# A change to a kernel

A Trainium2 kernel in Tile. Each change is traced through the code before it is run; then its result is given, and at the end why.

## The inputs

From the reference program:

~~~python
kernel_name = 'mk_seq_postln_d4_jaxref_r8_66d21c'
~~~

The reference program's inputs, by name, type and shape:

~~~text
L0_attn_tokens: float32 [8, 256, 128]
L0_attn_norm_w: float32 [128]
L0_attn_a: float32 [16, 64, 64]
L0_attn_b: float32 [16, 8, 64]
L0_attn_c: float32 [16, 64, 8]
L0_attn_skip: float32 [16, 8]
L0_attn_w_out: float32 [128, 128]
L0_attn_b_out: float32 [128]
L0_ffn_router_w: float32 [8, 128]
L0_ffn_w1: float32 [8, 128, 256]
L0_ffn_w2: float32 [8, 256, 128]
L1_attn_latent_queries: float32 [1, 64, 16, 8]
L1_attn_W_k: float32 [128, 128]
L1_attn_W_v: float32 [128, 128]
L1_attn_W_g: float32 [1024, 128]
L1_attn_W_p: float32 [128, 128]
L1_ffn_gate_w: float32 [64, 128]
L1_ffn_gate_bias: float32 [64]
L1_ffn_eg_w: float32 [64, 64, 128]
L1_ffn_eu_w: float32 [64, 64, 128]
L1_ffn_ed_w: float32 [64, 128, 64]
L1_ffn_sg_w: float32 [128, 128]
L1_ffn_su_w: float32 [128, 128]
L1_ffn_sd_w: float32 [128, 128]
L2_attn_Wq: float32 [128, 128]
L2_attn_Wk: float32 [128, 128]
L2_attn_Wv: float32 [128, 256]
L2_attn_Wg: float32 [128, 256]
L2_attn_Wgk: float32 [128, 4]
L2_attn_bgk: float32 [4]
L2_attn_Wo: float32 [256, 128]
L2_attn_gnorm_w: float32 [64]
L2_ffn_router_w: float32 [160, 128]
L2_ffn_expert_bias: float32 [160]
L2_ffn_w_gate: float32 [160, 64, 128]
L2_ffn_w_down: float32 [160, 128, 64]
L2_ffn_w_gate_shared: float32 [64, 128]
L2_ffn_w_down_shared: float32 [128, 64]
L3_attn_ln1_w: float32 [6, 128]
L3_attn_ln1_b: float32 [6, 128]
L3_attn_wq: float32 [6, 128, 128]
L3_attn_wk: float32 [6, 128, 128]
L3_attn_wv: float32 [6, 128, 128]
L3_attn_wo: float32 [6, 128, 128]
L3_attn_bo: float32 [6, 128]
L3_attn_ln2_w: float32 [6, 128]
L3_attn_ln2_b: float32 [6, 128]
L3_attn_w1: float32 [6, 128, 512]
L3_attn_w2: float32 [6, 512, 128]
L3_ffn_router_prob: float32 [4, 256, 4]
L3_ffn_norm_w: float32 [128]
L3_ffn_norm_b: float32 [128]
L3_ffn_q_w: float32 [128, 128]
L3_ffn_q_b: float32 [128]
L3_ffn_k_w: float32 [128, 128]
L3_ffn_k_b: float32 [128]
L3_ffn_v_w: float32 [128, 128]
L3_ffn_v_b: float32 [128]
L3_ffn_o_w: float32 [128, 128]
L3_ffn_o_b: float32 [128]
~~~

## The kernel

This version passes the check below. Parts that the changes do not touch are left out, as marked.

~~~python
from contextlib import ExitStack
import numpy as np
import concourse.bass as bass
import concourse.tile as tile
from concourse import mybir
from concourse.masks import make_identity
from concourse._compat import with_exitstack
F32 = mybir.dt.float32
I32 = mybir.dt.int32
U32 = mybir.dt.uint32
AF = mybir.ActivationFunctionType
ALU = mybir.AluOpType
AX = mybir.AxisListType
P = 128
B, T, D = 8, 256, 128
NT = B * T
NG = 4
GT = NT // NG
HT = NT // 2
TILE, BLOCK = 64, 8
EXPERTS, TOP = 160, 8
NEG = -1.0e30
class Lane:
    def __init__(self, tc, ctx, i):
        self.i = i
        self.small = ctx.enter_context(tc.tile_pool(name=f"small{i}", bufs=3))
        self.ps = ctx.enter_context(tc.tile_pool(name=f"ps_{i}", bufs=2, space=bass.MemoryType.PSUM))
        self.work = None
@with_exitstack
def tile_post_ln_blocks(ctx: ExitStack, tc: tile.TileContext, I, out: bass.AP):
    nc = tc.nc
    V, S, G, PE = nc.vector, nc.scalar, nc.gpsimd, nc.tensor
    const = ctx.enter_context(tc.tile_pool(name="const", bufs=1))
    lanes = [Lane(tc, ctx, i) for i in range(2)]
    norms = [ctx.enter_context(tc.tile_pool(name=f"norm{g}", bufs=2)) for g in range(NG)]
    xs = [ctx.enter_context(tc.tile_pool(name=f"xs{g}", bufs=2)) for g in range(NG)]
    dram = ctx.enter_context(tc.tile_pool(name="dram", bufs=1, space=bass.MemoryType.DRAM))
    def bank(pool):
        return pool.tile([P, 512], F32, tag=pool.name, name=pool.name)
    def quarters(t):
        return t.rearrange("p (a b) -> p a b", b=P)
    def load(pool, key, tag=None, by=None):
        ap = I[key]
        t = pool.tile(list(ap.shape), F32, tag=tag or key, name=tag or key)
        (by or nc.sync).dma_start(out=t, in_=ap)
        return t
    def load_row(pool, key):
        n = I[key].shape[1]
        t = pool.tile([P, n], F32, tag=key, name=key)
        nc.sync.dma_start(out=t, in_=I[key].partition_broadcast(P))
        return t
    ident = const.tile([P, P], F32, tag="ident", name="ident")
    make_identity(nc, ident)
    magic = const.tile([P, 16], U32, tag="magic", name="magic")
    V.memset(magic, 0x5F3759E0)
    ones = const.tile([P, 160], F32, tag="ones", name="ones")
    V.memset(ones, 1.0)
    def bc_last(ap, n):
        return ap.unsqueeze(len(ap.shape)).to_broadcast(list(ap.shape) + [n])
    def inv_sqrt(pool, var, n, eps, scale=1.0):
        def t(tag, dt=F32):
            return pool.tile([P, n], dt, tag=f"{tag}{n}", name=tag)
# ... lines 63 to 77 left out
    def normalize(g, dst, src, eps=1e-5):
        st = norms[g].tile([P, 4, 6], F32, tag="bn_st", name="bn_st")
        mv = norms[g].tile([P, 4, 2], F32, tag="bn_mv", name="bn_mv")
        for j in range(4):
            V.bn_stats(st[:, j, :], src[:, j, :])
            V.bn_aggr(mv[:, j, :], st[:, j, :])
        if roots[g]:
            r = norms[g].tile([P, 4], F32, tag="rs_y4", name="rs_y")
            i = S.activation(r, mv[:, :, 1], AF.Ln, bias=small_one[0]).ins
            behind(i, tables[0], "the tables have both functions")
            S.activation(r, r, AF.Exp, scale=-0.5)
        else:
            r = inv_sqrt(norms[g], mv[:, :, 1], 4, eps)
        off = norms[g].tile([P, 2], F32, tag="bn_off", name="bn_off")
        V.scalar_tensor_tensor(off, mv[:, 2:, 0], -1.0, r[:, 2:], ALU.mult, ALU.mult)
        for j in range(2):
            S.activation(
                dst[:, 2 + j, :], src[:, 2 + j, :], AF.Identity, bias=off[:, j : j + 1], scale=r[:, 2 + j : 3 + j]
            )
        for j in range(2):
            V.tensor_scalar(
                dst[:, j, :], src[:, j, :], mv[:, j, 0:1], r[:, j : j + 1], ALU.subtract, ALU.mult
            )
    def transpose4(src, pool):
        ps = quarters(bank(pool))
        for j in range(4):
            PE.transpose(ps[:, j, :], src[:, j, :], ident)
        return ps
    x, xT = [None] * NG, [None] * NG
    acc = [None] * NG
    def tokens(g, src):
        t = xs[g].tile([P, 4, D], F32, tag="x", name="x")
        normalize(g, t, src)
        return t
    def transposed(ln, g, src):
        t = xtp[g].tile([P, GT], F32, tag="xT", name="xT")
        S.copy(quarters(t), transpose4(src, ln.ps))
        return t
    def mixed(ln, g, src):
        x[g] = tokens(g, src)
        xT[g] = transposed(ln, g, x[g])
    def close(ln, g):
        y = xs[g].tile([P, GT], F32, tag="x", name="y")
        V.tensor_tensor(y, acc[g], xT[g], ALU.add)
        x[g] = tokens(g, transpose4(quarters(y), ln.ps))
        xT[g] = transposed(ln, g, x[g])
    def l0_attn(x):
        TB = 16
        cols = [slice(32 * c, 32 * c + 32) for c in range(4)]
        sides = [slice(0, 64), slice(64, 128)]
        with ExitStack() as es:
            wp = es.enter_context(tc.tile_pool(name="l0w", bufs=1))
            wk = es.enter_context(tc.tile_pool(name="l0k", bufs=2))
# ... lines 131 to 139 left out
            xnT = wp.tile([P, T // 2, 2, B], F32, tag="xnT", name="xnT")
            xd = wp.tile([P, T // 2, 2, 2, B], F32, tag="xd", name="xd")
            outsT = wp.tile([P, B, T], F32, tag="outsT", name="outsT")
            states = []
            for h in range(2):
                states.append([])
                for k in range(2):
                    t = wp.tile([P, TB * 4 * 32 + 8], F32, tag=f"st{h}{k}", name=f"st{h}{k}")
# ... lines 148 to 150 left out
            def scaled(m):
                ms = wk.tile([P, NG, 2], F32, tag="ms", name="ms")
                sq = wk.tile([P, D], F32, tag="sq1", name="sq")
                for g in range(NG):
                    for h in range(2):
# ... lines 156 to 158 left out
                        else:
                            i = V.scalar_tensor_tensor(
                                sq, xj, 1.0, xj, ALU.mult, ALU.mult, accum_out=ms[:, g, h : h + 1]
                            ).ins
                            behind(i, spread[-1], "the first half of the tokens goes ahead")
                r = inv_sqrt(wk, ms.rearrange("p g h -> p (g h)"), 2 * NG, 1e-4, 1.0 / D)
                xs = wk.tile([P, 2 * NG, D], F32, tag="xs", name="xs")
# ... lines 166 to 168 left out
            def spread_out(m, k, ps, fast):
                ts, bs = slice(m * P // 2, (m + 1) * P // 2), slice(4 * k, 4 * k + 4)
                src = ps.rearrange("p i (b u) -> p b u i", u=2)
                for u in range(2):
                    for e in range(2):
                        scale, to = normd[:, 2 * u + e : 2 * u + e + 1], xd[:, ts, u, e, bs]
                        if fast and e == 0:
                            S.activation(to, src[:, :, u, :], AF.Copy, scale=scale)
                        else:
                            spread.append(V.tensor_scalar(to, src[:, :, u, :], scale, None, ALU.mult).ins)
            def scan_norm(m, k, ps):
                ts, bs = slice(m * P // 2, (m + 1) * P // 2), slice(4 * k, 4 * k + 4)
                src = ps.rearrange("p i (b u) -> p b u i", u=2)
                for u in range(2):
                    V.tensor_scalar(xnT[:, ts, u, bs], src[:, :, u, :], normw, None, ALU.mult)
            def busy(n, after):
                ps = bank(lanes[1].ps)
                for _ in range(n):
                    i = PE.matmul(
                        ps, lhsT=ones[:, :P], rhs=ones[:, :P].unsqueeze(1).to_broadcast([P, 4, P]),
                        start=True, stop=True, skip_group_check=True,
                    ).ins
                    if after is not None:
                        behind(i, after, "between two stages of the preparation")
                return i
# ... lines 194 to 206 left out
            ps_m = es.enter_context(tc.tile_pool(name="ps_s", bufs=4, space=bass.MemoryType.PSUM))
            HB = TB // 2
            def inputs(n):
# ... lines 210 to 213 left out
                def product(u, h, s, c):
                    return PE.matmul(
                        us[h][sides[c], :, u, s, :, c, :],
                        lhsT=b_sb[:, u, 4 * h + 2 * s + c, :],
                        rhs=xd[:, n // 2 : (n + HB) // 2, u, :, :],
                        start=(u == 0 and s == 0),
                        stop=False,
                        skip_group_check=True,
                    )
# ... lines 223 to 227 left out
            def outputs(blk):
# ... lines 229 to 234 left out
                def product(u, k, q):
                    return PE.matmul(
                        pm[cols[q], u],
                        lhsT=c_sb[:, u, 2 * q + k, :],
                        rhs=st[q // 2][:, :, u, 2 * (q % 2) + k, :, 1, :],
                        start=(u == 0 and k == 0),
                        stop=(u == 1 and k == 1),
                        skip_group_check=True,
                    )
                def finish():
                    for u in range(2):
                        o = outsT[:, :, blk * TB : (blk + 1) * TB].rearrange("p b (t u) -> p t u b", u=2)[:, :, u]
                        V.scalar_tensor_tensor(o, xnT[:, ts, u], skip, pm[:, u, :, 0], ALU.mult, ALU.add)
                        V.tensor_tensor(o, pm[:, u, :, 1], o, ALU.add)
# ... lines 249 to 255 left out
            def in_turn(m):
                nonlocal last
                if last is not None:
                    behind(m.ins, last, "steps in turn")
                last = m.ins
            outs, finish, ended = [], None, [[], []]
            prev = [states[h][1][:, (TB - 1) * 128 :] for h in range(2)]
            for n in range(T):
                t, blk = n % TB, n // TB
                if TB + 8 <= n < TB + 16:
# ... lines 266 to 269 left out
                    if i == 3:
                        spread_out(1, k, halves[k], False)
                        scan_norm(1, k, halves[k])
                if t == 0 and blk:
                    outs, finish = outputs(blk - 1)
                if n % HB == 0:
# ... lines 276 to 278 left out
                for h in range(2):
# ... lines 280 to 296 left out
                    if t == 0 and blk > 1:
                        tc.add_manual_dep(
# ... lines 299 to 309 left out
                    for f in more:
                        in_turn(f())
                    if finish and not outs:
                        finish()
                        finish = None
# ... lines 315 to 318 left out
            for g in range(NG):
                xb = wk.tile([P, 4, D], F32, tag="sq", name="xb")
                i = V.scalar_tensor_tensor(
                    xb, x[g], 2.0, bout.unsqueeze(1).to_broadcast([P, 4, D]), ALU.mult, ALU.add
                ).ins
                behind(i, spread[-1], "what the scan waits for goes first")
                ps = quarters(bank(lanes[g % 2].ps))
                for j in range(4):
# ... lines 327 to 336 left out
    def experts(half, name, units, func, comb_d, rows, gated=False, shared=None, also=None):
# ... lines 338 to 341 left out
        def down(w, h, g, begin, end):
            PE.matmul(acc[g], lhsT=w, rhs=h, start=begin, stop=end, skip_group_check=True)
        def run(u, wg, wu, wd, bc, begin, end):
            for i, g in enumerate(half):
                pg = bank(ps_m)
                PE.matmul(pg, lhsT=wg, rhs=xT[g], start=True, stop=True)
                h = mp.tile([P, GT], F32, tag="h", name="h", bufs=4)
# ... lines 349 to 361 left out
        for u in range(units):
            c = u % chunk
            if c == 0:
                w = []
                for part in ("g", "u", "d") if gated else ("g", "d"):
                    t = mp.tile([P, chunk, P], F32, tag="w" + part, name="w" + part)
                    nc.sync.dma_start(out=t, in_=I[f"{name}_w{part}"][:, u : u + chunk, :])
                    w.append(t)
            if rows(u) != have:
                have = rows(u)
                bc = mp.tile([P, HT], F32, tag="bc", name="bc")
                n = P // len(have)
                for i, e in enumerate(have):
                    nc.sync.dma_start(
                        out=bc[i * n : (i + 1) * n, :], in_=comb_d[e : e + 1, :].partition_broadcast(n)
                    )
            run(
                u, w[0][:, c, :], w[1][:, c, :] if gated else None, w[-1][:, c, :], bc,
                u == 0, u == units - 1 and shared is None,
            )
        if shared is not None:
            run(units, *shared, None, False, True)
        while todo:
            down(*todo.pop(0))
    def l0_experts(half):
        experts(half, "F0", 16, AF.Gelu, comb0[half[0] // 2], lambda u: [u // 2], also=clear)
    def l1_experts(half):
        experts(half, "F1", 32, AF.Silu, comb1[half[0] // 2], lambda u: [2 * u, 2 * u + 1], True, shared1, clear_further)
    def clear(h, u, i, after):
        n = places // (4 * P)
        at = u * 2 + i
        for b in range(at * n // 32, (at + 1) * n // 32):
            blank(placed[h], b, after)
    def clear_further(h, u, i, after):
        if i == 0 and u % 2 == 1 and own_blocks + u // 2 < blocks:
            blank(made[h], own_blocks + u // 2, after)
    def blank(rows, b, after):
        ld = nc.sync.dma_start(
            out=rows[b * 4 * P : (b + 1) * 4 * P, :].rearrange("(p c) d -> p c d", c=4),
            in_=zero.unsqueeze(1).to_broadcast([P, 4, D]),
        ).ins
        tc.add_manual_dep(
            ld, after.name, mybir.DependencyInfo(mybir.DependencyClass.Sync, mybir.DependencyReason.DATA),
            reason="behind the scan",
        )
    def to_dram(ln, g, comb_d, cg, n):
        ps = bank(ln.ps)
        for j in range(4):
            PE.transpose(ps[:n, j * P : (j + 1) * P], cg[:, j, :], ident)
        ct = ln.route.tile([P, GT], F32, tag="ct", name="ct")[:n]
        S.copy(ct, ps[:n])
        nc.sync.dma_start(out=comb_d[g // 2][:, (g % 2) * GT : (g % 2 + 1) * GT], in_=ct)
# ... lines 414 to 423 left out
    def behind(ins, other, why):
        tc.add_manual_dep(
            ins, other.name, mybir.DependencyInfo(mybir.DependencyClass.NoSync, mybir.DependencyReason.DATA), reason=why
        )
    def pause(after, fills=3, columns=176):
        for _ in range(fills):
            after, last = G.memset(idle[:, :columns], 0.0).ins, after
            behind(after, last, "a rest between transfers")
        rest[0] = after
    def ranks(ln, g, sel, cg, rk, part):
# ... lines 434 to 447 left out
        PE.matmul(pc, lhsT=ones[:, :P], rhs=part[:, 2, :], start=True, stop=True)
        cnt = pp.tile([P, EXPERTS], F32, tag=f"cnt{g % 2}", name="cnt")
        V.tensor_copy(cnt, pc)
        upto[g], count[g] = rk, cnt
    def plan(half):
        n = EXPERTS
        def t(tag, dt=F32):
            return pp.tile([P, n], dt, tag=tag, name=tag)
        c0, c1 = (count[g] for g in half)
        whole, size, end, jump = t("whole", U32), t("size"), t("end"), t("jump")
        V.tensor_tensor(size, c0, c1, ALU.add)
        V.tensor_scalar(size, size, TILE - 1.0, TILE - 1.0, ALU.add, ALU.max)
        V.tensor_copy(whole, size)
        V.tensor_scalar(whole, whole, 0xFFFFFFFF - (TILE - 1), None, ALU.bitwise_and)
        V.tensor_scalar(size, whole, -float(TILE), 0.0, ALU.add, ALU.max)
        V.tensor_tensor_scan(end, ones, size, 0.0, ALU.mult, ALU.add)
        et = pp.tile([P, 1], F32, tag="et", name="et")
        own = t("own_c")
        V.scalar_tensor_tensor(own, end, tile_at, ones, ALU.is_le, ALU.mult, accum_out=et)
        pe = bank(lanes[0].ps)[:1, :P]
        PE.transpose(pe, et, ident)
        ei = pp.tile([1, P], I32, tag="ei", name="ei", bufs=2)
        V.tensor_copy(ei, pe)
        V.tensor_tensor(end, end, size, ALU.subtract)
        V.scalar_tensor_tensor(jump, end, TILE * (n - 1.0), first_at, ALU.add, ALU.subtract)
        placing[half[0] // 2] = []
        tile_of[half[0] // 2] = ei
        for g, c in zip(half, (None, c0)):
            place(lanes[g % 2], g, c, jump)
    def place(ln, g, before, jump):
        n, k, h = EXPERTS, TOP, g // 2
        at = upto[g]
# ... lines 480 to 488 left out
        p8 = ln.pick.tile([P, 4, 8], F32, tag="p8", name="p8")
        for j in range(4):
            V.max(out=p8[:, j, :], in_=at[:, j, :])
        p, q, rw = (ln.pick.tile([P, 4, k], U32, tag=f"pl{i}", name=f"pl{i}") for i in range(3))
# ... lines 493 to 513 left out
    def shares(ln, g):
        n, k = EXPERTS, TOP
        at, p8 = placed_at[g]
        w8 = ln.pick.tile([P, 4, 8], F32, tag="w8", name="w8")
        junk = ln.pick.tile([P, n], F32, tag="junk", name="junk", bufs=1)
        for h in range(2):
            pa = bank(ln.ps)[:, : 2 * n].rearrange("p (a b) -> p a b", b=n)
            S.copy(pa, at[:, 2 * h : 2 * h + 2, :])
            for i in range(2):
                j = 2 * h + i
                for c in range(k):
                    V.scalar_tensor_tensor(
                        junk, pa[:, i, :], p8[:, j, c : c + 1], weight[g][:, j, :], ALU.is_equal, ALU.mult,
                        accum_out=w8[:, j, c : c + 1],
                    )
        share[g] = w8
    def shared(ln, g):
        wg, wd = shared2
        m = wd.shape[0]
        h_ = silu2(ln.pick, m, bank(ln.ps), wg, xT[g])
        py = quarters(bank(ln.ps))
        for j in range(4):
            PE.matmul(py[:, j, :], lhsT=h_[:, j * P : (j + 1) * P], rhs=wd, start=True, stop=True)
        y = xs[g].tile([P, 4, D], F32, tag="x", name="yb")
        V.scalar_tensor_tensor(y, py, 0.5, x[g], ALU.mult, ALU.add)
        sums[g] = y
    def silu2(pool, m, ps, w, src):
        ps = ps[:m]
        PE.matmul(ps, lhsT=w, rhs=src, start=True, stop=True)
        t = pool.tile([P, GT], F32, tag="sh", name="sh", bufs=1)[:m]
        S.activation(t, ps, AF.Tanh, scale=0.5)
        V.scalar_tensor_tensor(t, t, 1.0, ps, ALU.add, ALU.mult)
        return t
    def routed_experts(half):
        hf = half[0] // 2
        n = TILE
        for blk in range(blocks):
# ... lines 551 to 573 left out
            for i in placing[hf]:
                tc.add_manual_dep(
# ... lines 576 to 594 left out
            xg = sp.tile([P, GT], F32, tag="xg", name="xg")
# ... lines 596 to 611 left out
            ob = sp.tile([P, 4, D], F32, tag="ob", name="ob")
            S.copy(ob, po)
            S.dma_start(out=made[hf][rows, :].rearrange("(p c) d -> p c d", c=4), in_=ob, cond=used)
    def gather(ln, g):
        y = sums[g]
        for j in range(4):
            got = gp.tile([P, 8, D], F32, tag="got", name="got")
# ... lines 619 to 629 left out
    def top_k(ln, dst, vals, work, n, k):
        m8 = ln.small.tile([P, 8], F32, tag="m8", name="m8")
        w2 = ln.pick.tile([P, 168], F32, tag="m_rep", name="m_rep", bufs=2)[:, : n + 8 - k]
        V.max(out=m8, in_=work)
        if k < 8:
            V.memset(m8[:, k:], NEG)
        V.match_replace(out=w2, in_to_replace=m8, in_values=work, imm_value=2.0 * NEG)
        V.tensor_tensor(dst, vals, w2[:, :n], ALU.not_equal)
        return m8
    def logits_of(ln, g, w, n):
        ps = bank(ln.ps)[:, : 4 * n].rearrange("p (a b) -> p a b", b=n)
        for j in range(4):
            PE.matmul(ps[:, j, :], lhsT=xT[g][:, j * P : (j + 1) * P], rhs=w, start=True, stop=True)
        return ps
    def route_tile(ln, n, tag):
        return ln.route.tile([P, 264], F32, tag=tag, name=tag)[:, : 4 * n].rearrange("p (a b) -> p a b", b=n)
    def parts(ln, tag, *sizes):
        t = ln.work.tile([P, sum(4 * n for n in sizes)], F32, tag=tag, name=tag)
        at, out = 0, []
        for n in sizes:
            out.append(t[:, at : at + 4 * n].rearrange("p (a b) -> p a b", b=n))
            at += 4 * n
        return out
    def divide(ln, sel, n, eps, scale):
        sm = ln.small.tile([P, 4], F32, tag="sm", name="sm")
        V.tensor_reduce(sm, sel, AX.X, ALU.add)
        if eps:
            V.tensor_scalar(sm, sm, eps, None, ALU.add)
        V.reciprocal(sm, sm)
        if scale != 1.0:
            V.tensor_scalar(sm, sm, scale, None, ALU.mult)
        V.tensor_tensor(sel, sel, bc_last(sm, n), ALU.mult)
    def l0_route(ln, g):
        lg, sel, ex = route_tile(ln, 14, "r1"), route_tile(ln, 8, "r2"), route_tile(ln, 8, "r3")
        ps = logits_of(ln, g, router0, 8)
        V.memset(lg[:, :, 8:], NEG)
        V.tensor_copy(lg[:, :, :8], ps)
        for j in range(4):
            m8 = top_k(ln, sel[:, j, :], lg[:, j, :8], lg[:, j, :], 8, 2)
            V.tensor_scalar(ex[:, j, :], lg[:, j, :8], m8[:, 0:1], None, ALU.subtract)
        S.activation(ex, ex, AF.Exp)
        V.tensor_tensor(ex, ex, sel, ALU.mult)
        divide(ln, ex, 8, 0.0, 1.0)
        to_dram(ln, g, comb0, ex, 8)
    def l1_route(ln, g):
# ... lines 675 to 677 left out
        gs = ln.small.tile([P, 4, 12], F32, tag="gs", name="gs")
        V.memset(gs[:, :, 8:], NEG)
        V.tensor_reduce(gs[:, :, :8], sc.rearrange("p a (g e) -> p a g e", e=8), AX.X, ALU.max)
        gm = ln.small.tile([P, 4, 8], F32, tag="gm", name="gm")
# ... lines 682 to 694 left out
        to_dram(ln, g, comb1, sel, 64)
    def l2_route(ln, g):
        pr, sel, rk = parts(ln, "zb", 160, 160, 160)
        for h in range(2):
# ... lines 699 to 714 left out
    def l1_attn(es):
        H, L = 16, 64
        sc = 1.0 / np.sqrt(8.0)
        cols = [slice(32 * c, 32 * c + 32) for c in range(4)]
        wp = es.enter_context(tc.tile_pool(name="a1w", bufs=1))
        for ln in lanes:
            ln.work = es.enter_context(tc.tile_pool(name=f"a1k{ln.i}", bufs=1))
# ... lines 722 to 725 left out
        def run(ln, g):
            wk = ln.work
            kT = wk.tile([P, 4, L], F32, tag="kT", name="kT")
            vs = wk.tile([P, 2, D], F32, tag="vs", name="vs")
            pT = wk.tile([P, 2, 8, P], F32, tag="pT", name="pT")
            xa = wk.tile([P, 4, L], F32, tag="xa", name="xa")
# ... lines 732 to 735 left out
            t = wk.tile([P, 4, L], F32, tag="rope", name="rope")
# ... lines 737 to 748 left out
            for jj in range(4):
# ... lines 750 to 753 left out
                s = wk.tile([P, 8, L], F32, tag="s", name="s", bufs=2)
# ... lines 755 to 757 left out
                m = ln.small.tile([P, 8], F32, tag="m", name="m")
# ... lines 759 to 761 left out
                z = ln.small.tile([P, 8], F32, tag="z", name="z")
# ... lines 763 to 770 left out
            xb = wk.tile([P, 4, D], F32, tag="s", bufs=2, name="xb")
            wT = wk.tile([P, GT], F32, tag="s", bufs=2, name="wT")
            for b in range(2):
                at = wk.tile([P, 8, 32], F32, tag="at", name="at")
# ... lines 775 to 778 left out
                gT = wk.tile([P, 8, T], F32, tag="gT", name="gT")
                for h in range(2):
                    i = 2 * b + h
                    gs = wk.tile([P, H, L], F32, tag="gs", name="gs", bufs=2)
                    m = ln.small.tile([P, H], F32, tag="gm", name="gm")
# ... lines 784 to 793 left out
                    z = ln.small.tile([P, H], F32, tag="gz", name="gz")
# ... lines 795 to 814 left out
            mixed(ln, g, xb)
        return run
    def l2_attn(es):
        H, DK, DV = 4, 32, 64
        wp = es.enter_context(tc.tile_pool(name="a2w", bufs=1))
        for ln in lanes:
            ln.work = es.enter_context(tc.tile_pool(name=f"a2k{ln.i}", bufs=1))
        wq, wkk, wvg, wgk, wo = (load(wp, "A2_" + k) for k in ("wq", "wk", "wvg", "wgk", "wo"))
        bgk, gnorm = load_row(wp, "A2_bgk"), load(wp, "A2_gnorm")
        V.tensor_scalar(wo, wo, gnorm, 0.5, ALU.mult, ALU.mult)
        tri, cmask, heads = load(wp, "A2_tri"), load(wp, "A2_mask"), load(wp, "A2_heads")
        def run(ln, g):
            wk, small = ln.work, ln.small
            qT = wk.tile([P, GT], F32, tag="qT", name="qT")
            kT = wk.tile([P, H, GT], F32, tag="zb", name="kT")
            z = small.tile([P, 4, H], F32, tag="z", name="z")
            V.tensor_tensor(
                z, logits_of(ln, g, wgk, H), bgk.unsqueeze(1).to_broadcast([P, 4, H]), ALU.add
            )
            e = small.tile([P, 4, H], F32, tag="e", name="e")
            S.activation(e, z, AF.Abs)
            S.activation(e, e, AF.Exp, scale=-1.0)
            S.activation(e, e, AF.Ln, bias=1.0)
            V.tensor_scalar(z, z, 0.0, None, ALU.min)
            V.tensor_tensor(z, z, e, ALU.subtract)
            V.tensor_scalar(z, z, 1.0 / 16.0, None, ALU.mult)
            pc = bank(ln.ps)[:, : 4 * H].rearrange("p (a b) -> p a b", b=H)
            for b in range(2):
                PE.matmul(pc[:, 2 * b, :], lhsT=tri[:, :P], rhs=z[:, 2 * b, :], start=True, stop=True)
                PE.matmul(pc[:, 2 * b + 1, :], lhsT=tri[:, P:], rhs=z[:, 2 * b, :], start=True, stop=False)
                PE.matmul(pc[:, 2 * b + 1, :], lhsT=tri[:, :P], rhs=z[:, 2 * b + 1, :], start=False, stop=True)
            ncum = small.tile([P, 4, H], F32, tag="ncum", name="ncum")
            V.tensor_scalar(ncum, pc, -1.0, None, ALU.mult)
            ps = bank(ln.ps)
            PE.matmul(ps, lhsT=wq, rhs=xT[g], start=True, stop=True)
            S.activation(qT, ps, AF.Copy, scale=DK**-0.5)
            ps = bank(ln.ps)
            PE.matmul(ps, lhsT=wkk, rhs=xT[g], start=True, stop=True)
            for h in range(H):
                S.activation(kT[:, h, :], ps, AF.Copy, scale=heads[:, h : h + 1])
            vs = wk.tile([P, 4, H * DV], F32, tag="vs", name="vs")
            gw = wk.tile([P, 4, H, DV], F32, tag="gw", name="gw")
            for j in range(4):
                ps = bank(ln.ps)
                PE.matmul(ps, lhsT=xT[g][:, j * P : (j + 1) * P], rhs=wvg, start=True, stop=True)
                V.tensor_copy(vs[:, j, :], ps[:, :256])
                pg = ps[:, 256:].rearrange("p (h d) -> p h d", d=DV)
                S.activation(gw[:, j, :, :], pg, AF.Tanh, scale=0.5)
                V.scalar_tensor_tensor(gw[:, j, :, :], gw[:, j, :, :], 1.0, pg, ALU.add, ALU.mult)
            xb = wk.tile([P, 4, D], F32, tag="xb", name="xb")
            oTs = []
            for b in range(2):
                c0, c1 = b * T, b * T + P
                decs = []
                for h in range(H):
                    pd = bank(ln.ps)
                    z0, z1 = (z[:, 2 * b + i, h : h + 1].to_broadcast([P, P]) for i in range(2))
                    PE.matmul(pd[:, :T], lhsT=z0, rhs=tri, start=True, stop=False)
                    PE.matmul(pd[:, P:T], lhsT=z1, rhs=tri[:, :P], start=False, stop=True)
                    dec = wk.tile([P, 3 * P], F32, tag="dec", name="dec", bufs=5)
                    V.scalar_tensor_tensor(
                        dec[:, :T], pd[:, :T], ncum[:, 2 * b, h : h + 1], cmask, ALU.add, ALU.add
                    )
                    V.scalar_tensor_tensor(
                        dec[:, T:], pd[:, P:T], ncum[:, 2 * b + 1, h : h + 1], cmask[:, :P], ALU.add, ALU.add
                    )
                    S.activation(dec, dec, AF.Exp)
                    ps = bank(ln.ps)
                    PE.matmul(ps[:, :T], lhsT=kT[:, h, c0:c1], rhs=qT[:, c0 : c0 + T], start=True, stop=True)
                    PE.matmul(ps[:, T : 3 * P], lhsT=kT[:, h, c1 : c1 + P], rhs=qT[:, c1 : c1 + P], start=True, stop=True)
                    V.tensor_tensor(dec, dec, ps[:, : 3 * P], ALU.mult)
                    decs.append(dec)
                po = bank(ln.ps)
                for h, dec in enumerate(decs):
                    hv = slice(h * DV, (h + 1) * DV)
                    o0, o1 = po[:, h * DV : (h + 1) * DV], po[:, 256 + h * DV : 256 + (h + 1) * DV]
                    PE.matmul(o0, lhsT=dec[:, :P], rhs=vs[:, 2 * b, hv], start=True, stop=True)
                    PE.matmul(o1, lhsT=dec[:, P:T], rhs=vs[:, 2 * b, hv], start=True, stop=False)
                    PE.matmul(o1, lhsT=dec[:, T:], rhs=vs[:, 2 * b + 1, hv], start=False, stop=True)
                o = wk.tile([P, 8, DV], F32, tag="o", name="o", bufs=2)
                po = po.rearrange("p (a d) -> p a d", d=DV)
                S.activation(o, po, AF.Square)
                ms = small.tile([P, 8], F32, tag="ms", name="ms")
                V.tensor_reduce(ms, o, AX.X, ALU.add)
                r = inv_sqrt(small, ms, 8, 1e-5, 1.0 / DV)
                V.tensor_tensor(o, po, bc_last(r, DV), ALU.mult)
                V.tensor_tensor(o, o, gw[:, 2 * b : 2 * b + 2, :, :].rearrange("p a h d -> p (a h) d"), ALU.mult)
                oT = wk.tile([P, 4, P], F32, tag="oT", name="oT", bufs=2)
                S.copy(oT, transpose4(o.rearrange("p (k h) d -> p k (h d)", h=2), ln.ps))
                oTs.append(oT)
            py = quarters(bank(ln.ps))
            for b in range(2):
                for t in range(2):
                    for k in range(2):
                        PE.matmul(
                            py[:, 2 * b + t, :], lhsT=oTs[b][:, 2 * t + k, :], rhs=wo[:, k, :],
                            start=(k == 0), stop=(k == 1),
                        )
            V.tensor_tensor(xb, py, x[g], ALU.add)
            mixed(ln, g, xb)
        return run
    def l3_attn(es):
        H, DH, DEPTH = 8, 16, 6
        wp = es.enter_context(tc.tile_pool(name="a3w", bufs=1))
        w = [[load(wp, f"A3_{k}{i}") for k in ("wqv", "wk", "wo", "w1", "w2")] for i in range(DEPTH)]
        lnp = {k: load(wp, "A3_" + k) for k in ("ln1_w", "ln1_b", "ln2_w", "ln2_b")}
        hmask = load(wp, "A3_hmask")
        bo = load_row(wp, "A3_bo")
        small_one[0] = wp.tile([P, 1], F32, tag="eps", name="eps")
        V.memset(small_one[0], 1e-5)
        def normed(ln, g, src, k, i):
            zn = ln.work.tile([P, 4, D], F32, tag="zn", name="zn")
            normalize(g, zn, src)
            if g >= 2 and i >= 2:
                ps = bank(ln.ps)
                for _ in range(2):
                    PE.matmul(ps, lhsT=src[:, 0, :], rhs=src.rearrange("p j d -> p (j d)"), start=True, stop=True)
            t = ln.work.tile([P, GT], F32, tag="nT", name="nT")
            S.activation(
                quarters(t), transpose4(zn, ln.ps), AF.Identity,
                bias=lnp[k + "_b"][:, i : i + 1], scale=lnp[k + "_w"][:, i : i + 1],
            )
            return t
        def layer(ln, g, y, i, wqv, wkk, wo, w1, w2):
            wk, small = ln.work, ln.small
            nT = normed(ln, g, y, "ln1", i)
            qs = wk.tile([P, 4 * H, DH], F32, tag="qs", name="qs")
            vs = wk.tile([P, 4, D], F32, tag="vs", name="vs")
            for hf in range(2):
                ps = bank(ln.ps).rearrange("p (s j d) -> p s j d", s=2, j=2)
                for j in range(2):
                    c = (2 * hf + j) * P
                    PE.matmul(ps[:, :, j, :], lhsT=nT[:, c : c + P], rhs=wqv, start=True, stop=True)
                qp = ps[:, 0, :, :].rearrange("p j (h d) -> p (j h) d", d=DH)
                qh = qs[:, 2 * H * hf : 2 * H * (hf + 1), :]
                m = small.tile([P, 2 * H], F32, tag="qm", name="qm")
                V.tensor_reduce(m, qp, AX.X, ALU.max)
                V.tensor_tensor(qh, qp, bc_last(m, DH), ALU.subtract)
                S.copy(vs[:, 2 * hf : 2 * hf + 2, :], ps[:, 1, :, :])
            S.activation(qs, qs, AF.Exp)
            z = small.tile([P, 4 * H], F32, tag="qz", name="qz")
            V.tensor_reduce(z, qs, AX.X, ALU.add)
            V.reciprocal(z, z)
            V.tensor_tensor(qs, qs, bc_last(z, DH), ALU.mult)
            pk = bank(ln.ps)
            PE.matmul(pk, lhsT=wkk, rhs=nT, start=True, stop=True)
            ek = wk.tile([P, 2, T], F32, tag="ek", name="ek")
            nm = small.tile([P, 2], F32, tag="nm", name="nm")
            kz = small.tile([P, 2], F32, tag="kz", name="kz")
            V.tensor_reduce(nm, pk.rearrange("p (b t) -> p b t", b=2), AX.X, ALU.max, negate=True)
            for b in range(2):
                S.activation(
                    ek[:, b, :], pk[:, b * T : (b + 1) * T], AF.Exp, bias=nm[:, b : b + 1],
                    accum_out=kz[:, b : b + 1],
                )
            V.reciprocal(kz, kz)
            ks = wk.tile([P, 4, D], F32, tag="ks", name="ks")
            S.copy(ks, transpose4(ek.rearrange("p b (t c) -> p (b t) c", c=P), ln.ps))
            qT = wk.tile([P, GT], F32, tag="qT", name="qT")
            S.copy(quarters(qT), transpose4(qs.rearrange("p (j h) d -> p j (h d)", h=H), ln.ps))
            pc = quarters(bank(ln.ps))
            cx = wk.tile([P, 2, D], F32, tag="cx", name="cx")
            for b in range(2):
                for t in range(2):
                    PE.matmul(
                        pc[:, b, :], lhsT=ks[:, 2 * b + t, :], rhs=vs[:, 2 * b + t, :],
                        start=(t == 0), stop=(t == 1),
                    )
                V.scalar_tensor_tensor(cx[:, b, :], pc[:, b, :], kz[:, b : b + 1], hmask, ALU.mult, ALU.mult)
            pa = bank(ln.ps)
            for b in range(2):
                PE.matmul(
                    pa[:, b * T : (b + 1) * T], lhsT=cx[:, b, :], rhs=qT[:, b * T : (b + 1) * T],
                    start=True, stop=True,
                )
            aT = wk.tile([P, GT], F32, tag="zn", name="aT")
            S.copy(aT, pa)
            po = quarters(bank(ln.ps))
            for j in range(4):
                PE.matmul(po[:, j, :], lhsT=aT[:, j * P : (j + 1) * P], rhs=wo, start=True, stop=True)
            y1 = wk.tile([P, 4, D], F32, tag="y1", name="y1")
            V.tensor_tensor(y1, y, bo[:, i * D : (i + 1) * D].unsqueeze(1).to_broadcast([P, 4, D]), ALU.add)
            V.tensor_tensor(y1, po, y1, ALU.add)
            nT = normed(ln, g, y1, "ln2", i)
            hT = wk.tile([P, 4, GT], F32, tag="hT", name="hT")
            for f in range(4):
                ph = bank(ln.ps)
                PE.matmul(ph, lhsT=w1[:, f * P : (f + 1) * P], rhs=nT, start=True, stop=True)
                S.activation(hT[:, f, :], ph, AF.Copy, scale=0.01)
                V.tensor_tensor(hT[:, f, :], ph, hT[:, f, :], ALU.max)
            po = quarters(bank(ln.ps))
            for j in range(4):
                for f in range(4):
                    PE.matmul(
                        po[:, j, :], lhsT=hT[:, f, j * P : (j + 1) * P], rhs=w2[:, f, :],
                        start=(f == 0), stop=(f == 3),
                    )
            y2 = wk.tile([P, 4, D], F32, tag="y2", name="y2")
            V.tensor_tensor(y2, po, y1, ALU.add)
            return y2
        def run(half):
            for g in half:
                lanes[g].work = es.enter_context(tc.tile_pool(name=f"a3k{g}", bufs=1))
            return lambda: layers(half)
        def layers(half):
            y = {g: x[g] for g in half}
            for i in range(DEPTH):
                for g in half:
                    roots[g] = g >= 2 or i >= 2
                    y[g] = layer(lanes[g], g, y[g], i, *w[i])
            for g in half:
                ln = lanes[g]
                xb = ln.work.tile([P, 4, D], F32, tag="zn", name="xb")
                V.tensor_tensor(xb, y[g], x[g], ALU.add)
                x[g] = tokens(g, xb)
        return run
    def l3_ffn(es):
        H, DH, SEG = 8, 16, 64
        width = [D >> e for e in range(4)]
        sc = D**-0.5
        wp = es.enter_context(tc.tile_pool(name="f3w", bufs=1))
        wq, wkk, wv, wo, nw, nb, qb, kb, first, strip = (
            load(wp, "F3_" + k) for k in ("q", "k", "v", "o", "norm_w", "norm_b", "qb", "kb", "first", "strip")
        )
        vb = load_row(wp, "F3_vb")
        for ln in lanes[:2]:
            ln.vals = wp.tile([P, 4, H, 32], F32, tag=f"vs{ln.i}", name=f"vs{ln.i}")
            G.memset(ln.vals, 1.0)
            ln.maxima = wp.tile([P, 2, 2, 2, 4, 32], F32, tag=f"mx{ln.i}", name=f"mx{ln.i}")
            G.memset(ln.maxima, 0.0)
            lanes[ln.i + 2].vals, lanes[ln.i + 2].maxima = ln.vals, ln.maxima
        ob = wp.tile([P, 2, D], F32, tag="ob", name="ob")
# ... lines 1047 to 1052 left out
        def run(ln, g, banks):
            wk = ln.work
            turn = [0]
            def score():
                turn[0] += 1
                return bank(banks[turn[0] % len(banks)])
            zn = wk.tile([P, 4, D], F32, tag="zn", name="zn")
            normalize(g, zn, x[g])
            nT = wk.tile([P, GT], F32, tag="nT", name="nT")
# ... lines 1062 to 1069 left out
            qk = wk.tile([P, 2, 2, GT], F32, tag="hT", name="qk")
            q = qk[:, 0]
            k = qk[:, 1], wp.tile([P, 2, GT], F32, tag=f"k{g % 2}", name="k")
# ... lines 1073 to 1093 left out
            at = wk.tile([P, 4, D], F32, tag="qs", name="at")
            strips = [(j, j % 2, slice(64 * (j // 2), 64 * (j // 2) + 64)) for j in (0, 2, 1, 3)]
            oT = [None]
            def maxima(b, i):
                bs, c = slice(b * T, (b + 1) * T), b * T + i * P
                mx = ln.maxima[:, b]
                ps = [score().rearrange("p (r c) -> p r c", r=2) for _ in strips]
                for r in range(2):
                    for j, o, hp in strips:
                        PE.matmul(ps[j][:, r, :], lhsT=q[hp, r, c : c + P], rhs=k[o][hp, r, bs], start=True, stop=True)
                for j in range(4):
                    V.tensor_reduce(mx[:, i, :, j, DH], ps[j], AX.X, ALU.max, negate=True)
            def shifted(b):
                pm = transpose4(ln.maxima[:, b].rearrange("p i r j c -> p (i r) (j c)"), ln.ps)
                for i in range(2):
                    qi = q[:, :, b * T + i * P : b * T + i * P + P]
                    V.tensor_tensor(qi, pm[:, 2 * i : 2 * i + 2, :], qi, ALU.add)
                oT[0] = wk.tile([P, 2, T], F32, tag="ek", name="oT")
            def values(b, r):
# ... lines 1113 to 1119 left out
                for j in range(4):
                    ex = wk.tile([P, 2, T], F32, tag=("vs", "ks", "qT", "y2")[j], name="ex")
# ... lines 1122 to 1124 left out
            def summed(b, r, exps):
                po = bank(ln.ps)[:, :T]
                for t in range(2):
                    for j in range(4):
                        PE.matmul(
                            po[32 * j : 32 * j + 32, :], lhsT=vs[:, 2 * b + t, 4 * r + j, :],
                            rhs=exps[j][:, t, :], start=(t == 0), stop=(t == 1), skip_group_check=True,
                        )
                S.copy(oT[0][:, r, :], po)
            def divided(b):
                pz = transpose4(oT[0].rearrange("p r (i c) -> p (r i) c", c=P), ln.ps)
                pz = pz.rearrange("p (r i) (j c) -> p r i j c", r=2, c=32)
                z = ln.small.tile([P, 2, 2, 4], F32, tag="qz", name="z")
                V.reciprocal(z, pz[:, :, :, :, DH])
                for r in range(2):
                    V.tensor_tensor(
                        at[:, 2 * b : 2 * b + 2, 64 * r : 64 * r + 64].rearrange("p i (j d) -> p i j d", d=DH),
                        pz[:, r, :, :, :DH], bc_last(z[:, r, :, :], DH), ALU.mult,
                    )
            maxima(0, 0)
            maxima(0, 1)
            shifted(0)
            for r in range(2):
                exps = values(0, r)
                maxima(1, r)
                summed(0, r, exps)
            divided(0)
            shifted(1)
            for r in range(2):
                summed(1, r, values(1, r))
            divided(1)
            aT = wk.tile([P, 4, P], F32, tag="nT", name="aT")
            pt = transpose4(at, ln.ps).rearrange("p (b j) (s c) -> p b j s c", b=2, s=2)
            at4 = aT.rearrange("p (b j) (s c) -> p b j s c", b=2, s=2)
            for e in range(4):
                to, src, keep = at4[:, :, e // 2, e % 2, :], pt[:, :, e // 2, e % 2, :], first[:, e : e + 1]
                if e % 2:
                    V.tensor_scalar(to, src, keep, None, ALU.mult)
                else:
                    S.activation(to, src, AF.Copy, scale=keep)
            py = quarters(bank(ln.ps))
            xb = wk.tile([P, 4, D], F32, tag="y1", name="xb")
            for t in range(2):
                xt = x[g].rearrange("p (b t) d -> p b t d", t=2)[:, :, t, :]
                xbt = xb.rearrange("p (b t) d -> p b t d", t=2)[:, :, t, :]
                pyt = py.rearrange("p (b t) d -> p b t d", t=2)[:, :, t, :]
                V.scalar_tensor_tensor(
                    xbt, xt, 2.0, ob[:, t, :].unsqueeze(1).to_broadcast([P, 2, D]), ALU.mult, ALU.add
                )
                for b in range(2):
                    PE.matmul(pyt[:, b, :], lhsT=aT[:, 2 * b + t, :], rhs=wo, start=True, stop=True)
                for s in range(2):
                    m, sp = width[2 * t + s], slice(s * SEG, (s + 1) * SEG)
                    V.tensor_tensor(xbt[sp, :, :m], pyt[sp, :, :m], xbt[sp, :, :m], ALU.add)
            xn = tokens(g, xb)
            nc.sync.dma_start(out=out[g * GT : (g + 1) * GT, :].rearrange("(j p) d -> p j d", p=P), in_=xn)
        return run
    first, second = (0, 1), (2, 3)
    def stage(run, route, half):
        for g in half:
            ln = lanes[g % 2]
            close(ln, g)
            run(ln, g)
            route(ln, g)
    def gathers(half):
        for g in half:
            gather(lanes[g % 2], g)
    with ExitStack() as moe:
        mw = moe.enter_context(tc.tile_pool(name="moe_s", bufs=1, side="right"))
        pp = moe.enter_context(tc.tile_pool(name="plan", bufs=1, side="right"))
        xtp = [moe.enter_context(tc.tile_pool(name=f"xtp{g}", bufs=1, side="right")) for g in range(NG)]
        for ln in lanes:
            ln.pick = moe.enter_context(tc.tile_pool(name=f"pick{ln.i}", bufs=2, side="right"))
        first_at = mw.tile([P, EXPERTS], F32, tag="first_at", name="first_at")
        G.iota(first_at, pattern=[[TILE, EXPERTS]], base=0, channel_multiplier=0, allow_small_or_imprecise_dtypes=True)
        comb0 = [dram.tile([8, HT], F32, tag=f"comb0{h}", name=f"comb0{h}") for h in range(2)]
        comb1 = [dram.tile([64, HT], F32, tag=f"comb1{h}", name=f"comb1{h}") for h in range(2)]
        idle = mw.tile([P, 176], F32, tag="idle", name="idle")
        x0 = []
        with ExitStack() as es:
            xp = es.enter_context(tc.tile_pool(name="x0", bufs=NG))
            for g in range(NG):
                x0.append(xp.tile([P, 4, D], F32, tag="x0", name="x0"))
                (nc.sync if g < 2 else S).dma_start(
                    out=x0[g], in_=I["x"][g * GT : (g + 1) * GT, :].rearrange("(j p) d -> p j d", p=P)
                )
            zero = mw.tile([P, D], F32, tag="zero", name="zero")
            G.memset(zero, 0.0)
            l0_attn(x0)
            router0, router1, router2 = (load(mw, k) for k in ("F0_router", "F1_gate_w", "F2_router"))
            upper, tile_at = load(mw, "upper"), load(mw, "tile_at")
            bias1, bias2 = load_row(mw, "F1_gate_bias"), load_row(mw, "F2_bias")
            shared1 = tuple(load(mw, k) for k in ("F1_sg", "F1_su", "F1_sd"))
            shared2 = load(mw, "F2_sg"), load(mw, "F2_sd")
        placed = [dram.tile([places, D], F32, tag=f"placed{h}", name=f"placed{h}") for h in range(2)]
        made = [dram.tile([places, D], F32, tag=f"made{h}", name=f"made{h}") for h in range(2)]
        ps_m, ps_o = (
            moe.enter_context(tc.tile_pool(name=k, bufs=2, space=bass.MemoryType.PSUM)) for k in ("ps_m", "ps_o")
        )
        sp = moe.enter_context(tc.tile_pool(name="sp", bufs=2, side="right"))
        for i in range(2):
            weights2.append(sp.tile([P, BLOCK * 3 * TILE], F32, tag=f"w{i}", name="w", bufs=1))
            rows2.append(sp.tile([P, 4, D], F32, tag=f"xb{i}", name="xb", bufs=1))
            G.memset(weights2[i], 0.0)
        gp = moe.enter_context(tc.tile_pool(name="got", bufs=2, side="right"))
        es = moe.enter_context(ExitStack())
        with ExitStack() as dense:
            mp = dense.enter_context(tc.tile_pool(name="moe", bufs=2, side="right"))
            for ln in lanes:
                ln.route = dense.enter_context(tc.tile_pool(name=f"route{ln.i}", bufs=1, side="right"))
            for g in range(NG):
                l0_route(lanes[g % 2], g)
            l0_experts(first)
            run = l1_attn(es)
            stage(run, l1_route, first)
            l0_experts(second)
            stage(run, l1_route, second)
            l1_experts(first)
            es.close()
            run = l2_attn(es)
            stage(run, l2_route, first)
            plan(first)
            l1_experts(second)
        routed_experts(first)
        for g in first:
            shares(lanes[g % 2], g)
        stage(run, l2_route, second)
        plan(second)
        gathers(first)
        es.close()
        layers = l3_attn(ctx)
        run = layers(first)
        routed_experts(second)
        for g in second:
            shares(lanes[g % 2], g)
        tables[0] = S.preload_act_table_set("natural_log_exp_and_others").ins
        for i in tangents:
            behind(tables[0], i, "behind the last tangent")
        gathers(second)
    lanes += [Lane(tc, ctx, i) for i in (2, 3)]
    last = l3_ffn(ctx)
    run()
    for g in first:
        last(lanes[g], g, [lanes[0].ps, lanes[1].ps])
    layers(second)()
    for g in second:
        last(lanes[g], g, [lanes[g].ps, lanes[g % 2].ps])
def _layout(d):
    a = {k: np.asarray(v) for k, v in d.items()}
    f = np.float32
    o = {"x": a["L0_attn_tokens"].reshape(NT, D)}
    stacks = [
        [[4 * q + h for h in pair] for q in range(4) for pair in order]
        for order in (((0, 1), (2, 3)), ((0, 2), (1, 3)))
    ]
    za = np.zeros((2, 64, 2, 8, 64), f)
    zb = np.zeros((16, 8, 2, 8, 64), f)
    zc = np.zeros((2, 64, 2, 8, 4, 8), f)
    zd = np.zeros((16, 8, 2, 2), f)
    for u in range(2):
        for i, stack in enumerate(stacks[u]):
            for e, h in enumerate(stack):
                za[e, :, u, i, :] = a["L0_attn_a"][h]
                zb[h, :, u, i, :] = a["L0_attn_b"][h]
                zc[e, :, 1 - u, i, h % 4, :] = a["L0_attn_c"][h]
                zd[h, :, u, e] = a["L0_attn_norm_w"].reshape(16, 8)[h]
    o["L0_a"] = za.reshape(P, 2, 8, 64)
    o["L0_b"] = zb.reshape(P, 2, 8, 64)
    o["L0_c"] = zc.reshape(P, 2, 8, 32)
    o["L0_norm_d"] = zd.reshape(P, 4)
    o["L0_norm_w"] = a["L0_attn_norm_w"].reshape(P, 1)
    o["L0_skip"] = a["L0_attn_skip"].reshape(P, 1)
    o["L0_w_outT"] = a["L0_attn_w_out"].T
    o["L0_b_out"] = a["L0_attn_b_out"].reshape(1, D)
    def rows_of(w):
        return w.reshape(-1, P, w.shape[-1]).transpose(1, 0, 2)
    o["F0_router"] = a["L0_ffn_router_w"].T
    o["F0_wg"] = a["L0_ffn_w1"].transpose(1, 0, 2).reshape(P, 16, P)
    o["F0_wd"] = rows_of(a["L0_ffn_w2"].reshape(-1, D))
    wk = a["L1_attn_W_k"]
    o["A1_wk"] = wk.T
    o["A1_wks"] = wk.reshape(64, 2, D)[:, ::-1].reshape(D, D).T
    o["A1_wv"], o["A1_wg"], o["A1_wp"] = (a["L1_attn_W_" + k].T for k in "vgp")
    z = np.zeros((16, 8, 8, 2, 64), f)
    for h in range(16):
        z[h, :, h // 2, h % 2, :] = a["L1_attn_latent_queries"][0, :, h, :].T
    o["A1_q"] = z.reshape(P, 8, P)
    inv = f(1.0) / f(10000.0) ** (np.arange(0, 8, 2, dtype=f) / f(8))
    pos = (128 * np.arange(2)[:, None] + np.arange(64)[None]).astype(f)
    ang = pos[None] * inv[(np.arange(P) % 8) // 2][:, None, None]
    o["A1_cos"] = np.cos(ang).astype(f)
    o["A1_sin"] = (np.sin(ang) * np.where(np.arange(P) % 2, 1, -1)[:, None, None]).astype(f)
    lat = np.arange(P)
    o["A1_cmask"] = np.where(np.arange(64)[None] <= lat[:, None] % 64, 0, NEG).astype(f)
    o["A1_bmask"] = (
        (np.arange(8)[None, :, None] % 2 * 2 + lat[:, None, None] // 64) == lat[None, None, :32] // 8
    ).astype(f)
    o["F1_gate_w"] = a["L1_ffn_gate_w"].T
    o["F1_gate_bias"] = a["L1_ffn_gate_bias"].reshape(1, 64)
    for k in "gu":
        o["F1_w" + k] = a[f"L1_ffn_e{k}_w"].reshape(-1, D).T.reshape(P, 32, P)
    o["F1_wd"] = rows_of(a["L1_ffn_ed_w"].transpose(0, 2, 1).reshape(-1, D))
    o["F1_sg"], o["F1_su"], o["F1_sd"] = (a[f"L1_ffn_{k}_w"].T for k in ("sg", "su", "sd"))
    w, d = a["L2_ffn_w_gate"].transpose(0, 2, 1), a["L2_ffn_w_down"].transpose(0, 2, 1)
    o["F2_wg"], o["F2_wd"] = w.transpose(1, 0, 2), d.reshape(-1, P, D).transpose(1, 0, 2)
    o["F2_w"] = np.concatenate([w, np.tile(d, (1, 2, 1))], 2)
    o["F2_router"] = a["L2_ffn_router_w"].T
    o["F2_bias"] = a["L2_ffn_expert_bias"].reshape(1, 160)
    o["F2_sg"] = a["L2_ffn_w_gate_shared"].T
    o["F2_sd"] = a["L2_ffn_w_down_shared"].T
    o["upper"] = np.triu(np.ones((P, P), f))
    o["tile_at"] = (TILE * np.arange(P, dtype=f)).reshape(P, 1)
    o["A2_wq"], o["A2_wk"], o["A2_wgk"] = (a["L2_attn_" + k] for k in ("Wq", "Wk", "Wgk"))
    o["A2_wvg"] = np.concatenate([a["L2_attn_Wv"], a["L2_attn_Wg"]], 1)
    o["A2_bgk"] = a["L2_attn_bgk"].reshape(1, 4)
    o["A2_gnorm"] = np.tile(a["L2_attn_gnorm_w"], 2).reshape(P, 1)
    o["A2_wo"] = rows_of(a["L2_attn_Wo"])
    later = np.arange(T)[None] >= np.arange(P)[:, None]
    o["A2_tri"] = later.astype(f)
    o["A2_heads"] = (np.arange(P)[:, None] // 32 == np.arange(4)[None]).astype(f)
    o["A2_mask"] = np.where(later, 0, NEG).astype(f)
    for k in ("ln1_w", "ln1_b", "ln2_w", "ln2_b"):
        o["A3_" + k] = a["L3_attn_" + k].T
    o["A3_bo"] = a["L3_attn_bo"].reshape(1, -1)
    o["A3_hmask"] = (lat[:, None] // 16 == lat[None] // 16).astype(f)
    for i in range(6):
        o[f"A3_wqv{i}"] = np.concatenate([a["L3_attn_wq"][i], a["L3_attn_wv"][i]], 1)
        for k in ("wk", "wo", "w1"):
            o[f"A3_{k}{i}"] = a["L3_attn_" + k][i]
        o[f"A3_w2{i}"] = rows_of(a["L3_attn_w2"][i])
    def spread(w):
        z = np.zeros(w.shape[:-1] + (2, 4, 32), w.dtype)
        z[..., :16] = w.reshape(w.shape[:-1] + (2, 4, 16))
        return z.reshape(w.shape[:-1] + (2, P))
    for k in "qk":
        o["F3_" + k] = spread(a[f"L3_ffn_{k}_w"].T)
        o[f"F3_{k}b"] = spread(a[f"L3_ffn_{k}_b"]).T.copy()
# ... lines 1362 to 1371 left out
def kernel(**inputs):
# ... lines 1373 to 1377 left out
    for name, a in _layout(inputs).items():
        arrays[f"in_{name}_dram"] = a
        args[name] = nc.dram_tensor(
            f"in_{name}_dram", a.shape, mybir.dt.from_np(a.dtype), kind="ExternalInput"
        ).ap()
    out = nc.dram_tensor("out_0_dram", (NT, D), F32, kind="ExternalOutput").ap()
# ... lines 1384 to 1388 left out
~~~

## The check

Each version is built for the chip and then run in the instruction-level simulator with its race detector on. The run must end, and the outputs must be finite and agree with the reference within bounds. A version can fail by a data race, a semaphore race, a deadlock, NaN or inf, wrong values, a read of memory that it has not written, or a refusal by the build. The simulator fills memory that was never written with NaN and refuses most reads of bytes that still belong to an earlier tile. Tile gives a tile its slot at its first write; tiles of one tag take their slots in the order in which the code first writes them, while other ready work may be reordered; a deadlock over slots is found when the kernel is built.

## Change 1, to the kernel above

~~~diff
--- before.py
+++ after.py
@@ -925,10 +925,6 @@
         def normed(ln, g, src, k, i):
             zn = ln.work.tile([P, 4, D], F32, tag="zn", name="zn")
             normalize(g, zn, src)
-            if g >= 2 and i >= 2:
-                ps = bank(ln.ps)
-                for _ in range(2):
-                    PE.matmul(ps, lhsT=src[:, 0, :], rhs=src.rearrange("p j d -> p (j d)"), start=True, stop=True)
             t = ln.work.tile([P, GT], F32, tag="nT", name="nT")
             S.activation(
                 quarters(t), transpose4(zn, ln.ps), AF.Identity,
@@ -1245,10 +1241,10 @@
             stage(run, l2_route, first)
             plan(first)
             l1_experts(second)
+        stage(run, l2_route, second)
         routed_experts(first)
         for g in first:
             shares(lanes[g % 2], g)
-        stage(run, l2_route, second)
         plan(second)
         gathers(first)
         es.close()
~~~

### Trace

1. The hunks, in order.
   - Hunk 1, `normed` in `l3_attn`: drops one `bank(ln.ps)` tile and two `PE.matmul` into it, for g of 2 or 3 and i of 2 to 5. It touches PSUM tag `ps_0`/`ps_1` or the lane's own.
   - Hunk 2, the main sequence: moves `stage(run, l2_route, second)` from after `shares(first)` to before `routed_experts(first)`. It moves the first writes of that stage in `ln.work` (`a2k0`, `a2k1`, bufs=1), `ln.ps` (bufs=2), `ln.pick`, `ln.small`, `norm2`/`norm3`, `xs2`/`xs3`, `xtp` and `pp`.

2. Hunk 1: does anything read the removed tile? Its local `ps` is never named again in `normed`; the next line takes a new bank through `transpose4(zn, ln.ps)`. The matmuls only kept the PE occupied. Every later matmul into those banks states its own `start=True` or is a transpose, so no accumulation relies on bits left by them. Tile creates the waits for the remaining accesses itself. Closed.

3. Hunk 2, inputs of the moved call. `close(ln, g)` for g=2, 3 reads `acc[g]` and `xT[g]`. `acc` is completed by `l1_experts(second)`, whose `while todo: down(*todo.pop(0))` ends before the moved line. `run` is still the `l2_attn` closure, since `es.close()` follows later. `route_tile`'s pool is closed with `dense`, but the printed lines of `l2_route` use `parts`, meaning `ln.work`. Closed.

4. Tag `cnt{g % 2}` in `pp`, bufs=1: g=2 takes the slot of g=0's `cnt0`. Its printed readers are in `plan(first)`: `V.tensor_tensor(size, c0, c1, ALU.add)` and the `before` argument of `place`. `plan(first)` still stands before the moved stage. Closed on the printed lines.

5. Tag `p8` in `ln.pick`, bufs=2. Lane 0 writes g=0's in `plan(first)` and g=2's in `plan(second)`; `shares(first)` lies between them as before. Closed.

6. Tag `zb` in `ln.work`, bufs=1. Two users exist per group: `kT = wk.tile([P, H, GT], F32, tag="zb", name="kT")`, 4 x 512 x 4 = 8192 bytes per partition, and `parts(ln, "zb", 160, 160, 160)`, 480 x 4 x 4 = 7680 bytes. On lane 0 the first-write order is kT(g=0), zb(g=0), kT(g=2), zb(g=2), all in one slot.

7. Who reads zb(g=0) last? `l2_route` unpacks it as `pr, sel, rk`. `ranks(ln, g, sel, cg, rk, part)` ends in `upto[g], count[g] = rk, cnt`; `place` begins `at = upto[g]` and takes `V.max(out=p8[:, j, :], in_=at[:, j, :])`. `shares` then opens with `at, p8 = placed_at[g]` and reads it by `S.copy(pa, at[:, 2 * h : 2 * h + 2, :])`. The call of `ranks` and the store to `placed_at` are left out, but the names and shapes carry `rk` through. So zb(g=0) is alive until `shares(lanes[0], 0)`.

8. Before the change `shares(first)` preceded `stage(..., second)`, so zb(g=0) could be released before kT(g=2) needed its slot. Now kT(g=2) is written first in code: `S.activation(kT[:, h, :], ps, AF.Copy, scale=heads[:, h : h + 1])` waits for the release of zb(g=0), which waits for the `S.copy` in `shares(lanes[0], 0)`.

9. Could the scheduler simply pull that `S.copy` forward? Its destination is `pa = bank(ln.ps)`, tag `ps_0`, bufs=2. Tiles of that tag are first written in code order. Between the `ps` that feeds kT(g=2) and this `pa` lie the banks of `wvg`, `pd`, `ps`, `po`, `transpose4` and `py` for g=2. The bank feeding kT stays held until kT is written, leaving one other slot to cycle. The score product `PE.matmul(ps[:, :T], lhsT=kT[:, h, c0:c1], ...)` needs kT itself, and its bank comes before `pa`. So `pa` waits for that score bank to be first written, that matmul waits for kT, kT waits for zb(g=0), and zb(g=0) waits for the copy into `pa`. The circle is closed on both lanes, g=1 against g=3 likewise.

10. Would it instead be stale data? Slot allocation waits for the release by all accessors of the earlier tile, so kT does not overwrite `rk` early; the cycle stops the schedule instead.

11. Remaining places: `weight[g]` is assigned in lines left out; it cannot open the cycle. `gathers(first)` reads `sums[g]` and `share[g]` of the first half, whose pools `xs0`/`xs1` the moved stage does not use.

12. Weighing: hunk 1 is harmless. Hunk 2 puts the rewrite of a single-slot tag before the last reader of its old tile, while that reader stands behind the rewrite in the PSUM tag's order. This holds on every schedule and is expected to be found as a slot deadlock at build, before any value is computed.

Verdict before the run: it deadlocks (chance of passing: 4 in 100).

### Result

The version deadlocked.

~~~text
DeadlockException: Deadlock detected!
Tile kT_9435 (needed by I-9464, InstActivation from kernel.py::854) is waiting for a slot of tag 'zb' of pool 'a2k0' (bufs=1); all of that tag's slots are held by zb_7684.
Tile kT_9826 (needed by I-9855, InstActivation from kernel.py::854) is waiting for a slot of tag 'zb' of pool 'a2k1' (bufs=1); all of that tag's slots are held by zb_8075.
If the tiles on a line above must be live at the same time, raise bufs= for their tag or give some of them another tag.
  line 1380, in kernel: with _tile.TileContext(nc, schedule_with_timeline_sim=True) as tc:
~~~

## Trying a fix

Steps 6 to 9 found it: `kT_9435` and `kT_9826` want the single `zb` slots of `a2k0` and `a2k1`, held by `zb_7684` and `zb_8075`, the first half's route tiles. The moved stage set it off. `kT` and the second half's route tile both need a slot that the first half does not hold until `shares`.

~~~diff
--- before.py
+++ after.py
@@ -695,5 +695,5 @@
         to_dram(ln, g, comb1, sel, 64)
     def l2_route(ln, g):
-        pr, sel, rk = parts(ln, "zb", 160, 160, 160)
+        pr, sel, rk = parts(ln, "za" if g < 2 else "zb", 160, 160, 160)
         for h in range(2):
             ps = bank(ln.ps)[:, :320].rearrange("p (a b) -> p a b", b=160)
~~~

The first half's `pr`, `sel` and `rk` move to tag `za`, so `zb` serves kT(g=0), kT(g=2) and the second half's route tile, each released before the next must be written. `za` adds 7680 bytes per partition in each lane, 15360 in all, while the `moe` pool is still open, so SBUF may not fit. A left-out single-slot tile that also lives until `shares`, perhaps `weight[g]`, could deadlock next. Space is the greater risk. Chance of passing: 54 in 100.

The patched version was refused by the build.

~~~text
ValueError: Not enough space for pool "a2k1" with 43 kb per partition, max_allocated=0 in MemoryType.SB. There was 38.125 kb per partition left
  Pool allocated at kernel.py:821
  line 1381, in kernel: tile_post_ln_blocks(tc, args, out)
~~~

### A second try, on top of the first

The first try's cause is not refuted, but its patch fell short on SBUF, before the schedule could show whether the deadlock is gone. In KiB per partition, `a2k1` needs 43 and has 38.125. The printed tags give exactly that 43: `qT` 2, `zb` 8, `vs` 4, `gw` 4, `xb` 2, `dec` 7.5, `o` 4, `oT` 4, `za` 7.5. The two lanes together may take 43 + 38.125 = 81.125, so 40.5625 each, and 2.4375 must go from each. `dec` keeps five slots, though only the four of `decs` are live together. `xb` is written after the last `o` and has its size, 4 x 128 against 8 x 64, so it can take a slot of `o`. That saves 1.5 and 2, leaving 39.5 per lane. All of `za` stays, because `weight[g]` may lie in it.

~~~diff
--- before.py
+++ after.py
@@ -862,5 +862,5 @@
                 S.activation(gw[:, j, :, :], pg, AF.Tanh, scale=0.5)
                 V.scalar_tensor_tensor(gw[:, j, :, :], gw[:, j, :, :], 1.0, pg, ALU.add, ALU.mult)
-            xb = wk.tile([P, 4, D], F32, tag="xb", name="xb")
+            xb = wk.tile([P, 4, D], F32, tag="o", name="xb", bufs=2)
             oTs = []
             for b in range(2):
@@ -872,5 +872,5 @@
                     PE.matmul(pd[:, :T], lhsT=z0, rhs=tri, start=True, stop=False)
                     PE.matmul(pd[:, P:T], lhsT=z1, rhs=tri[:, :P], start=False, stop=True)
-                    dec = wk.tile([P, 3 * P], F32, tag="dec", name="dec", bufs=5)
+                    dec = wk.tile([P, 3 * P], F32, tag="dec", name="dec", bufs=4)
                     V.scalar_tensor_tensor(
                         dec[:, :T], pd[:, :T], ncum[:, 2 * b, h : h + 1], cmask, ALU.add, ALU.add
~~~

Two pools of 39.5 take 79 of 81.125 KiB, so the refusal should go. The fourth `dec` needs no fifth slot, and the `po` products release all four before the next b writes one. `xb` waits only for an `o` whose transposes stand earlier in code, and its own reader is `mixed`. The remaining risk is the order fault itself: a left-out tile of one slot that lives until `shares`, or a hand-written order in a left-out line. Chance of passing: 72 in 100.

The patched version passed the check.

The run confirms that a separate `za` tile for the first half ends the circle and that the trimmed pools fit; it was not run on a chip. The patch cures the fault for the check. It gives up the fifth `dec` slot and the own slot of `xb`. Writing `shares` of the first half ahead of the moved stage would need no extra SBUF. Whether `weight[g]` lies in `za` stays open.

## Why change 1 failed

With one slot to a tag, a new tile waits for the last use of the old one. If that use writes a tile of another tag whose write order puts it behind work on the new tile, no order exists. This comes from the check's rule on first writes. Before the change, `shares(first)` stood ahead of the stage, so the copies out of `at` came before the next `kT`. The PSUM half is read from the code.

On a chip. The build stops while the instructions are being ordered, so no program exists and nothing reaches a chip.

The trace in hindsight. The steps that decided it are 6 to 9. Recounted, kT takes 4 x 512 x 4 = 8192 bytes and the `parts` tile 4 x 480 = 1920 elements, times 4 bytes, 7680; both agree with the trace. Two side remarks are wrong, and neither touches the verdict. Step 2 says that every later matmul into those banks states its own `start=True` or is a transpose. Matmuls such as those with `start=(f == 0)` also run with it false; each such group opens with a true one, so the conclusion of the step holds. Step 11 places `share[g]` in `xs0`/`xs1`, but it is `w8`, a tile of `ln.pick`; in the printed code only `shares` writes tag `w8`. Step 1 left the PSUM tag of hunk 1 open between `ps_0`/`ps_1` and the lane's own; it is the lane's own, `ps_2` or `ps_3`, since `layer` is called with `lanes[g]`. Step 7 rested on left-out lines for the call of `ranks` and the store to `placed_at`; the message settles that a `zb` tile was still held. Step 11 left `weight[g]` open, and no run says whether it shares that tile, since `za` took all three parts. Hunk 1, closed in step 2, is also in the patched version, so its removal did no harm to the check there; no run tested it alone.

To carry over. When a stage that needs a slot of a tag is moved ahead of other calls, check whether all slots of that tag, be it one or more, are still held by tiles that those calls use. If so, find the last use of the tile that must be released first, and check whether anything that this use needs, such as a slot for its own output, waits behind work of the moved stage that needs the new tile. If the cure is a further slot, count the SBUF it takes before the run.
